# A change to a kernel

A Trainium2 kernel in raw Bass. Each change is traced through the code before it is run; then its result is given, and at the end why.

## The inputs

The reference program's inputs, by name, type and shape:

~~~text
x: float32 [2048, 256]
adj: float32 [2048, 2048]
L0_gnn_weight: float32 [256, 256]
L0_gnn_bias: float32 [256]
L0_gnn_node_w: float32 [256, 1]
L0_gnn_edge_w: float32 [256, 256]
L1_gnn_W_sa: float32 [256, 256]
L1_gnn_a_sa: float32 [1, 512]
L1_gnn_W_gcnb: float32 [256, 256]
L1_gnn_b_gcnb: float32 [256]
L1_gnn_Wa: float32 [1, 512]
L1_gnn_ba: float32 [1]
L1_gnn_Wb: float32 [1, 512]
L1_gnn_bb: float32 [1]
L2_gnn_weight: float32 [256, 256]
L3_gnn_W1: float32 [256, 512]
L3_gnn_b1: float32 [512]
L3_gnn_W2: float32 [512, 512]
L3_gnn_b2: float32 [512]
L3_gnn_W3: float32 [512, 256]
L3_gnn_b3: float32 [256]
~~~

## The kernel

This version passes the check below. Parts that the changes do not touch are left out, as marked.

~~~python
from contextlib import ExitStack
import numpy as np
import concourse.bass as bass
from concourse import mybir
F32 = mybir.dt.float32
F32R = mybir.dt.float32r
BF16 = mybir.dt.bfloat16
F16 = mybir.dt.float16
ALU = mybir.AluOpType
ACT = mybir.ActivationFunctionType
AX_X = mybir.AxisListType.X
RMAX = bass.bass_isa.ReduceOp.max
RADD = bass.bass_isa.ReduceOp.add
HI, LO = 0, 1
class Chain:
    def __init__(self, eng, sem):
        self.eng, self.sem, self.base, self.n = eng, sem, 0, 0
    def link(self, ins):
        ins.then_inc(self.sem, 1)
        self.n += 1
        self.eng.wait_ge(self.sem, self.base + self.n)
    def enter(self, i, per_round):
        self.start, self.per_round = self.base + self.n, per_round
        self.base, self.n = i * per_round + self.start, 0
    def leave(self, rounds):
        assert self.n == self.per_round, (self.n, self.per_round)
        self.base, self.n = self.start + rounds * self.per_round, 0
def wait_from(eng, sem, value):
    if not isinstance(value, int) or value > 0:
        eng.wait_ge(sem, value)
def pause(eng, turns):
    eng.sem_inc(turns, 1)
def tile(tensor, t):
    return tensor[:, bass.ds(t, 1), :].rearrange("p a d -> p (a d)")
def build(nc, x_in, adj_in, w0_in, b0_in, node_in, edge_in, wsa_in, asa_in, wg_in, bg_in,
          wa_in, ba_in, wb_in, bb_in, wl2_in, W1_in, b1_in, W2_in, b2_in, W3_in, b3_in, out):
    N, D = x_in.shape
    HID = W1_in.shape[1]
    P = 128
    T = N // P
    KD = D // P
    KH = HID // P
    CB = 512
    B = N // CB
    TB = CB // P
    HALF = N // 2
    BIG = 9.0e15
    FAR = 1.0e38
    EPS = 1e-5
    SLOPE = 0.01
    XS = 2048.0
    TOP = 16384.0
    RE = 4
    PAIRS = T // 2
    G_BANK = (6, 7, 4, 5)
    AGG_TILES = (4, 3, 3, 2, 2, 2)
    AHEAD = 3
# ... lines 58 to 61 left out
    def w_tiles(w):
        return w.rearrange("(k p) n -> p k n", p=P)
    def vec_row(v):
        return v.rearrange("(a n) -> a n", a=1).to_broadcast([P, v.shape[0]])
    ctx = ExitStack()
    with ctx:
        def sb(stack, name, shape, dt=F32):
            return stack.enter_context(nc.sbuf_tensor(name, shape, dt))
        def pair(stack, name, shape, dt=F32R):
            return [sb(stack, name + n, shape, dt) for n in ("_hi", "_lo")]
        def sem(name):
            return ctx.enter_context(nc.semaphore(name))
        adjT = sb(ctx, "adjT", [P, T, N], BF16)
        x = sb(ctx, "x", [P, T, D])
        ident = sb(ctx, "ident", [P, P])
        identb = sb(ctx, "identb", [P, P], BF16)
# ... lines 78 to 91 left out
        adjf = sb(ctx, "adjf", [P, 2, HALF])
        room = adjf[:, :, :].rearrange("p a b -> p (a b)")
        def in_room(first, *shape):
            flat = room[:, first:first + int(np.prod(shape))]
            return flat.rearrange("p (a b) -> p a b", a=shape[0]) if len(shape) == 2 else flat
# ... lines 97 to 105 left out
        hT = pair(lay0, "hT", [P, KD, N])
        sup = sb(lay0, "sup", [P, T, 2 * D], F32R)
        nl = sb(lay0, "nl", [P, T])
        nst = sb(lay0, "nst", [P, 5])
        hst = pair(lay0, "hst", [P, 2, KD, P])
        pre0 = ExitStack()
        w0x = sb(pre0, "w0x", [P, KD, D + 2])
        we = sb(pre0, "we", [P, KD, D])
        w0s = pair(pre0, "w0s", [P, KD, D + 2])
        wes = pair(pre0, "wes", [P, KD, D])
        xT0 = pair(pre0, "xT0", [P, KD, N])
        pre0.close()
        main0 = ExitStack()
        em = sb(main0, "em", [P, 2, N])
        PT = pair(main0, "PT", [P, T, P])
        adjb = sb(main0, "adjb", [P, N], BF16)
        fill = sb(main0, "fill", [P, N], BF16)
        mx = sb(main0, "mx", [P, 2, 2])
        negm = sb(main0, "negm", [P, 2])
        Z = sb(main0, "Z", [P, 2])
        rowf = sb(main0, "rowf", [P, 2, 3])
        main0.close()
        lay0.close()
        lay123 = ExitStack()
        x16 = sb(lay123, "x16", [P, 2, T, D], F16)
        agg = pair(lay123, "agg", [P, KD, CB])
        lay1 = ExitStack()
        H = pair(lay1, "H", [P, T, D + 2])
        slrow = sb(lay1, "slrow", [P, N])
        ex = sb(lay1, "ex", [P, T, 4])
        vj = sb(lay1, "vj", [P, T, 1])
# ... lines 137 to 167 left out
        F = sb(w3, "F", [P, T, D])
# ... lines 169 to 173 left out
        G = sb(lay23, "G", [P, T + AHEAD, HID])
        lay23.close()
        lay123.close()
        ps = ctx.enter_context(nc.psum_tensor("ps", [P, 8, CB], F32))
        def bank(n, cols=CB):
            return ps[:, n, 0:cols]
        def g16(t, part, c0=0, cols=HID):
            return G[:, t, :].bitcast(F16)[:, part * HID + c0:part * HID + c0 + cols]
        f16 = x16[:, :, :, :].rearrange("p a t d -> p (a t d)").rearrange("p (t c) -> p t c", t=T)
        x_landed = [sem(f"x_landed{c}") for c in range(B)]
        w0_landed, adj_landed = sem("w0_landed"), [sem(f"adj_landed{k}") for k in range(2)]
        bias1_landed = sem("bias1_landed")
        wt1_landed, wt2_landed = sem("wt1_landed"), sem("wt2_landed")
        wh_landed, w3_landed = sem("wh_landed"), sem("w3_landed")
        const_ready = sem("const_ready")
        w_ready = sem("w_ready")
        wp_hi, wp_ready = sem("wp_hi"), sem("wp_ready")
        p0_mm, p0_hi, p0_lo = sem("p0_mm"), sem("p0_hi"), sem("p0_lo")
        node_max, node_gmax, node_neg = sem("node_max"), sem("node_gmax"), sem("node_neg")
        node_exp, node_sum = sem("node_exp"), sem("node_sum")
        h_staged, e_mm, e_read, e_maxed = sem("h_staged"), sem("e_mm"), sem("e_read"), sem("e_maxed")
        adj_cast, adj_tr, adj_ev = sem("adj_cast"), sem("adj_tr"), [sem(f"adj_ev{k}") for k in range(2)]
        fill_ready, exp_done = sem("fill_ready"), sem("exp_done")
        pt_tr, pt_hi, pt_lo = sem("pt_tr"), sem("pt_hi"), sem("pt_lo")
        pv_mm, pv_read, xb_ready, xb_used = sem("pv_mm"), sem("pv_read"), sem("xb_ready"), sem("xb_used")
        y_normed = sem("y_normed")
        var_ready, rstd_ready = sem("var_ready"), sem("rstd_ready")
        turns = sem("turns")
        act_own, dve_own, pool_own = sem("act_own"), sem("dve_own"), sem("pool_own")
        l0_done, l1_done, l2_done = sem("l0_done"), sem("l1_done"), sem("l2_done")
        h1_done, h2_done = sem("h1_done"), sem("h2_done")
        conv_hi, conv_lo = sem("conv_hi"), sem("conv_lo")
        agg_mm, agg_hi, agg_lo = sem("agg_mm"), sem("agg_hi"), sem("agg_lo")
        wlb_ready = sem("wlb_ready")
        p1_mm, p1_hi, p1_lo, ex_ready = sem("p1_mm"), sem("p1_hi"), sem("p1_lo"), sem("ex_ready")
        w_exp, H_ready = sem("w_exp"), sem("H_ready")
        tm_ready, ef_ready, es_lo, e_used = sem("tm_ready"), sem("ef_ready"), sem("es_lo"), sem("e_used")
# ... lines 211 to 219 left out
        CREDITS = {"act": ((h_f, 2), (r_copied, 2), (relu_ready, TB)), "dve": ((h_lo, 2), (y2_ready, 2))}
        block = ctx.enter_context(nc.Block())
        ctx.enter_context(nc.allow_non_contiguous_dma(reason="a few columns of weights and biases"))
        @block.sync
        def _(sp):
            x_tiles = x_in.rearrange("(t p) d -> p t d", p=P)
            for c in range(B):
                sp.dma_start(x[:, TB * c:TB * c + TB, :], x_tiles[:, TB * c:TB * c + TB, :]).then_inc(x_landed[c], 16)
                if c == 0:
                    sp.dma_start(we[:, :, :], w_tiles(edge_in)).then_inc(w0_landed, 16)
                    sp.dma_start(w0x[:, :, 0:D], w_tiles(w0_in)).then_inc(w0_landed, 16)
                    sp.dma_start(w0x[:, :, D:D + 1], w_tiles(node_in)).then_inc(w0_landed, 16)
                    sp.dma_start(brow[:, :], vec_row(b0_in)).then_inc(w0_landed, 16)
            def load_adj(t):
                for k in range(2):
                    wait_from(sp, adj_cast, 2 * (t - 1) + k + 1)
                    sp.dma_start(adjf[:, k, :], adj_in[bass.ds(t * P, P), k * HALF:(k + 1) * HALF]) \
                        .then_inc(adj_landed[k], 16)
            sp.wait_ge(p0_lo, P0_GROUPS)
            load_adj(0)
            with sp.Fori(1, T) as t:
                load_adj(t)
            sp.wait_ge(adj_cast, 2 * T)
            sp.dma_start(wsx[:, :, 0:D], w_tiles(wsa_in)).then_inc(wt1_landed, 16)
            sp.dma_start(arow, asa_in.to_broadcast([P, 2 * D])).then_inc(wt1_landed, 16)
            sp.dma_start(wgx[:, :, 0:D], w_tiles(wg_in)).then_inc(wt1_landed, 16)
            for g, (w, b) in enumerate(((wa_in, ba_in), (wb_in, bb_in))):
                cols = w.rearrange("a (s k p) -> p s k a", s=2, p=P)
                sp.dma_start(wgx[:, :, D + g:D + g + 1], cols[:, 0, :, :]).then_inc(wt1_landed, 16)
                sp.dma_start(wsx[:, :, D + 2 + g:D + 3 + g], cols[:, 1, :, :]).then_inc(wt1_landed, 16)
            sp.wait_ge(l0_done, 4)
            for g, b in enumerate((ba_in, bb_in)):
                sp.dma_start(bab[:, 0, g:g + 1], vec_row(b)).then_inc(bias1_landed, 16)
            sp.dma_start(brow[:, :], vec_row(bg_in)).then_inc(bias1_landed, 16)
            sp.wait_ge(H_ready, 2)
            sp.dma_start(wlf[:, :, :], w_tiles(wl2_in)).then_inc(wt2_landed, 16)
            sp.wait_ge(l1_done, 4)
# ... lines 257 to 264 left out
            with sp.Fori(0, T // 2) as i:
                for u in range(2):
                    sp.wait_ge(y_normed, 3 * T + 2 * i + u + 1)
                    sp.dma_start(out[bass.ds((2 * i + u) * P, P), :], ob[:, u, :]).then_inc(o_stored[u], 16)
            for u in range(2):
                sp.wait_ge(o_stored[u], 16 * (T // 2))
        @block.gpsimd
        def _(pool):
# ... lines 273 to 281 left out
            def norm_factor(m, u):
                pool.wait_ge(var_ready, m + 1)
                own.link(nc.gpsimd.tensor_tensor(rstd[:, u, 0:1], mv[:, u, 1:2], epsc[:, :], ALU.add))
                nc.gpsimd.tensor_tensor(rstd[:, u, 1:2], rstd[:, u, 0:1], mhalf[:, 0:1], ALU.pow) \
                    .then_inc(rstd_ready, 1)
            def stage_h(t, u):
                wait_from(pool, e_mm, 2 * (t - 1))
                for part in (HI, LO):
                    nc.gpsimd.tensor_copy(hst[part][:, u, :, :],
                                          hT[part][:, :, bass.ds(t * P, P)].bitcast(F32)).then_inc(h_staged, 1)
            def bias_x(t, u, before=0):
                wait_from(pool, xb_used, before + t)
                nc.gpsimd.tensor_tensor(xb[:, u, :], tile(x, t), brow[:, :], ALU.add).then_inc(xb_ready, 1)
            pool.wait_ge(w0_landed, 64)
            for c in range(B):
# ... lines 297 to 320 left out
            for t in range(T):
                nc.gpsimd.tensor_scalar(x16[:, HI, t, :], x[:, t, :], XS, None, ALU.mult).then_inc(conv_hi, 1)
            pool.wait_ge(w_ready, 2)
            for part in (HI, LO):
# ... lines 325 to 363 left out
        def _(pe):
            mm = nc.tensor.matmul
            def project(to, s, cols, w, width, tiles=None):
                tiles = tiles or range(KD)
                for k in tiles:
                    for a, b in ((HI, HI), (HI, LO), (LO, HI)):
                        ins = mm(to, s[a][:, k, cols], w[b][:, k, 0:width],
                                 start=(k == 0 and (a, b) == (HI, HI)),
                                 stop=(k == tiles[-1] and a == LO))
                return ins
            pe.wait_ge(const_ready, 3)
            for n in range(P0_GROUPS):
# ... lines 376 to 384 left out
                elif n < 4 * B:
# ... lines 386 to 389 left out
                    for k in range(KD):
                        for p, q in ((HI, HI), (HI, LO), (LO, HI)):
                            ins = mm(bank(to), wes[p][:, k, o * P:(o + 1) * P], xT0[q][:, k, b * CB:(b + 1) * CB],
                                     start=(k == 0 and (p, q) == (HI, HI)), stop=(k == KD - 1 and p == LO))
                else:
                    t = n - 4 * B
                    ins = project(bank(to, D + 2), xT0, slice(t * P, (t + 1) * P), w0s, D + 2)
                ins.then_inc(p0_mm, 1)
            def scores(t, u, banks):
                pe.wait_ge(h_staged, 2 * (t + 1))
                for c in banks:
                    if c % 2 == 0:
                        wait_from(pe, e_read, 2 * (t - 1) + c // 2 + 1)
                    for k in range(KD):
                        for p, q in ((HI, HI), (HI, LO), (LO, HI)):
                            ins = mm(bank(c), hst[p][:, u, k, :], hT[q][:, k, c * CB:(c + 1) * CB],
                                     start=(k == 0 and (p, q) == (HI, HI)), stop=(k == KD - 1 and p == LO))
                    if c % 2:
                        ins.then_inc(e_mm, 1)
            def adj_transpose(t, k):
                pe.wait_ge(adj_cast, 2 * t + k + 1)
                wait_from(pe, adj_ev[1 - k], t + k)
                to = ps[:, 6, :].bitcast(BF16)
                for j in range(T // 2):
                    c = k * HALF + j * P
                    ins = nc.tensor.transpose(to[:, j * P:(j + 1) * P], adjb[:, c:c + P], identb[:, :])
                ins.then_inc(adj_tr, 1)
            def weighted(t, u, between=lambda: None, after=lambda: None):
                def turn(g):
                    n = t * TB + g
                    if g == 0:
                        pe.wait_ge(exp_done, t + 1)
                    wait_from(pe, pt_lo, n - 1)
                    for j in range(4):
                        jt = 4 * g + j
                        ins = nc.tensor.transpose(ps[:, 4 + g % 2, j * P:(j + 1) * P],
                                                  em[:, u, jt * P:(jt + 1) * P], ident[:, :])
                    ins.then_inc(pt_tr, 1)
                def times(g):
                    pe.wait_ge(pt_lo, t * TB + g + 1)
                    if g == 0:
                        wait_from(pe, pv_read, t)
                    for j in range(4):
                        jt = 4 * g + j
                        for part in ((HI, LO) if jt == 0 else (LO, HI)):
                            if part == HI:
                                ins = mm(bank(7), PT[HI][:, jt, :], sup[:, jt, :], start=(jt == 0),
                                         stop=(jt == T - 1))
                            else:
                                ins = mm(bank(7, D), PT[LO][:, jt, :], sup[:, jt, 0:D], start=False, stop=False,
                                         skip_group_check=True)
                    return ins
                turn(0)
                turn(1)
                between()
                times(0)
                turn(2)
                times(1)
                turn(3)
                times(2)
                after()
                times(3).then_inc(pv_mm, 1)
            def round0(t, u):
                if isinstance(t, int) and t == 0:
                    scores(t, u, range(B))
                    adj_transpose(t, 0)
                    adj_transpose(t, 1)
                    return
                scores(t, u, range(B - 1))
                def between():
                    scores(t, u, (B - 1,))
                    adj_transpose(t, 0)
                weighted(t - 1, 1 - u, between, lambda: adj_transpose(t, 1))
            round0(0, 0)
            round0(1, 1)
            with pe.Fori(0, T // 2 - 1) as i:
                for u in range(2):
                    round0(2 * i + 2 + u, u)
            weighted(T - 1, 1)
            pe.drain().then_inc(l0_done, 1)
            pe.wait_ge(l0_done, 4)
            for n in range(P1_GROUPS):
                if n >= 4:
                    pe.wait_ge(p1_hi, n - 3)
                    pe.wait_ge(p1_lo, min(n - 3, P1_SPLITS))
                to = n % 4
                if n < 2 * B:
                    b, f = n // KD, n % KD
                    for k in range(TB):
                        ins = nc.tensor.transpose(ps[:, to, k * P:(k + 1) * P],
                                                  x[:, b * TB + k, f * P:(f + 1) * P], ident[:, :])
                elif n < P1_SPLITS:
# ... lines 482 to 494 left out
                ins.then_inc(p1_mm, 1)
            def aggregate_tiles(layer, b, f, jts, diag=False):
                for jt in jts:
                    if jt == 0:
# ... lines 499 to 513 left out
                    if jt == T - 1:
                        ins.then_inc(agg_mm, 1)
            def aggregate(layer, b, f, diag=False):
                aggregate_tiles(layer, b, f, range(T), diag)
            def attend(b, pair):
                pe.wait_ge(es_lo, b * PAIRS + pair + 1)
                if pair == 0:
                    wait_from(pe, z_ready, b * TB)
                for jt in (2 * pair, 2 * pair + 1):
                    for k in range(TB):
                        for p, q in ((HI, HI), (HI, LO), (LO, HI)):
                            ins = mm(bank(k, D + 2), es[p][:, jt % RE, k * P:(k + 1) * P], H[q][:, jt, :],
                                     start=(jt == 0 and (p, q) == (HI, HI)), stop=(jt == T - 1 and p == LO))
                ins.then_inc(e_used, 1)
            def neighbours(b):
                pe.wait_ge(agg_lo, (b + 1) * KD)
                for k in range(TB):
                    project(bank(G_BANK[k], D + 2), agg, slice(k * P, (k + 1) * P), wgs, D + 2).then_inc(g_mm, 1)
            def block1(b):
                first = 0
                wait_from(pe, g_ev, b * TB)
                for pair in range(PAIRS):
                    if pair < len(AGG_TILES):
                        for jt in range(first, first + AGG_TILES[pair]):
                            for f in range(KD):
                                aggregate_tiles(0, b, f, (jt,))
                        first += AGG_TILES[pair]
                    attend(b, pair)
                    if pair == len(AGG_TILES) - 1:
                        neighbours(b)
            pe.wait_ge(H_ready, 2)
            block1(0)
            with pe.Fori(1, B) as b:
                block1(b)
            pe.drain().then_inc(l1_done, 1)
            def out2(b):
                pe.wait_ge(w_ready, 3)
                for k in range(TB):
                    if k == 0:
                        pe.wait_ge(agg_lo, (B + b + 1) * KD)
                    pe.wait_ge(relu_ready, TB + (b - 1) * TB + k + 1)
                    project(bank(k, D), agg, slice(k * P, (k + 1) * P), wls, D).then_inc(o2_mm, 1)
            for jt in range(T):
                for f in range(KD):
                    aggregate_tiles(1, 0, f, (jt,), diag=True)
            with pe.Fori(1, B) as b:
                aggregate(1, b, 0, diag=True)
                out2(b - 1)
                aggregate(1, b, 1, diag=True)
            out2(B - 1)
            pe.drain().then_inc(l2_done, 1)
            def hidden1(b):
                pe.wait_ge(agg_lo, (2 * B + b + 1) * KD)
                for o in range(KH):
                    pe.wait_ge(h_f, 2 + b * KH + o - 1)
                    for k in range(KD):
                        for p, q in ((HI, HI), (HI, LO), (LO, HI)):
                            ins = mm(bank(o % 2), W1s[p][:, k, o * P:(o + 1) * P], agg[q][:, k, :],
                                     start=(k == 0 and (p, q) == (HI, HI)), stop=(k == KD - 1 and p == LO))
                    ins.then_inc(h_mm, 1)
            def rows(b, ws, width):
                for k in range(TB):
                    n = b * TB + k
                    pe.wait_ge(r_copied, 2 + n - 1)
                    for o in range(KH):
                        if k == 0:
                            pe.wait_ge(h_lo, 2 + b * KH + o + 1)
                        for p, q in ((HI, HI), (HI, LO), (LO, HI)):
                            ins = mm(bank(2 + k % 2, width), hh[p][:, o, k * P:(k + 1) * P], ws[q][:, o, :],
                                     start=(o == 0 and (p, q) == (HI, HI)), stop=(o == KH - 1 and p == LO))
                    ins.then_inc(r_mm, 1)
# ... lines 585 to 596 left out
            def hidden2(b, o):
                pe.wait_ge(h_f, 2 + (B + b - 1) * KH + o + 1)
                for jt in range(T):
                    for part in (HI, LO):
                        ins = mm(bank(4 + o), g16(jt, part, o * P, P), adjT[:, jt, bass.ds(b * CB, CB)],
                                 start=(jt == 0 and part == HI), stop=(jt == T - 1 and part == LO))
                ins.then_inc(h_mm, 1)
# ... lines 604 to 619 left out
            def out3(t, u):
                wait_from(pe, o3_read, t - 1)
                for jt in range(T):
                    if isinstance(t, int) and t == 0:
                        pe.wait_ge(c3_lo, T + jt + 1)
                    ins = mm(bank(u), adjT[:, jt, bass.ds(t * P, P)], f16[:, jt, :], start=(jt == 0),
                             stop=(jt == T - 1))
                ins.then_inc(o3_mm, 1)
            out3(0, 0)
            out3(1, 1)
            with pe.Fori(1, T // 2) as i:
                for u in range(2):
                    out3(2 * i + u, u)
        @block.scalar
        def _(act):
            own = Chain(act, act_own)
            for s, n in CREDITS["act"]:
                act.sem_inc(s, n)
            run = nc.scalar.activation
            for n in range(P0_GROUPS):
                act.wait_ge(p0_mm, n + 1)
                b, f, t = n // KD % B, n % KD, n - 4 * B
                to = (xT0[HI][:, f, b * CB:(b + 1) * CB] if n < 2 * B else
                      hT[HI][:, f, b * CB:(b + 1) * CB] if n < 4 * B else sup[:, t, 0:D])
                run(to, bank(4 + n % 4, CB if n < 4 * B else D), ACT.Copy).then_inc(p0_hi, 1)
            def cast(t):
                for k in range(2):
                    act.wait_ge(adj_landed[k], 16 * (t + 1))
                    wait_from(act, adj_tr, 2 * (t - 1) + k + 1)
                    wait_from(act, fill_ready, t)
                    run(adjb[:, k * HALF:(k + 1) * HALF], adjf[:, k, :], ACT.Copy,
                        accum_out=tile(deg, t)[:, k:k + 1]).then_inc(adj_cast, 1)
            def pt_high(t, g):
                act.wait_ge(pt_tr, t * TB + g + 1)
                run(PT[HI][:, 4 * g:4 * g + 4, :], bank(4 + g % 2).rearrange("p (a b) -> p a b", b=P), ACT.Copy) \
                    .then_inc(pt_hi, 1)
            def round0(t, u, more=True):
                if not (isinstance(t, int) and t == 0):
                    for g in range(4):
                        pt_high(t - 1, g)
                act.wait_ge(e_maxed, t + 1)
                wait_from(act, pv_read, t - 1)
                run(em[:, u, :], em[:, u, :], ACT.Exp, bias=negm[:, u:u + 1], accum_out=Z[:, u:u + 1]) \
                    .then_inc(exp_done, 1)
                act.wait_ge(adj_tr, 2 * t + 2)
                run(adjT[:, T // 2:T, bass.ds(t * P, P)],
                    ps[:, 6, :].bitcast(BF16).rearrange("p (a b) -> p a b", b=P), ACT.Copy).then_inc(adj_ev[1], 1)
                if more:
                    cast(t + 1)
            cast(0)
            act.wait_ge(node_neg, 1)
            run(nl[:, :], nl[:, :], ACT.Exp, bias=nst[:, 2:3], accum_out=nst[:, 3:4]).then_inc(node_exp, 1)
            round0(0, 0)
            round0(1, 1)
            with act.Fori(1, T // 2 - 1) as i:
                for u in range(2):
                    round0(2 * i + u, u)
            round0(T - 2, 0)
            round0(T - 1, 1, more=False)
            for g in range(4):
                pt_high(T - 1, g)
            act.drain().then_inc(l0_done, 1)
            act.wait_ge(l0_done, 4)
            for n in range(P1_GROUPS):
                act.wait_ge(p1_mm, n + 1)
                b, f, t = n // KD, n % KD, n - 2 * B
                if n < 2 * B:
                    run(xT1[HI][:, f, b * CB:(b + 1) * CB], bank(n % 4), ACT.Copy).then_inc(p1_hi, 1)
                elif n < P1_SPLITS:
                    own.link(run(vj[:, t, :], ps[:, n % 4, D:D + 1], ACT.Exp, scale=-SLOPE))
                    run(H[HI][:, t, 0:D], bank(n % 4, D), ACT.Copy, scale=vj[:, t, :]).then_inc(p1_hi, 1)
                else:
                    b = n - P1_SPLITS
                    run(slrow[:, b * CB:(b + 1) * CB], bank(n % 4), ACT.Copy).then_inc(p1_hi, 1)
            run(H[HI][:, :, D:D + 1], vj[:, :, :], ACT.Copy).then_inc(H_ready, 1)
            act.wait_ge(ex_ready, 1)
            run(wi[:, :], ex[:, :, 1], ACT.Exp, scale=SLOPE).then_inc(w_exp, 1)
            def agg_high(layer, b, f):
                act.wait_ge(agg_mm, (layer * B + b) * KD + f + 1)
                run(agg[HI][:, f, :], bank(4 + f), ACT.Copy, scale=1.0 / XS).then_inc(agg_hi, 1)
            def edge_exp(b, pair):
                n, s = b * PAIRS + pair, slice(2 * pair % RE, 2 * pair % RE + 2)
                act.wait_ge(tm_ready, 2 * (n + 1))
                wait_from(act, e_used, n + 1 - RE // 2)
                run(es[HI][:, s, :], tm[:, s, :], ACT.Exp, scale=SLOPE - 1.0)
                wait_from(act, es_lo, n + 1 - RE // 2)
                run(ef[:, s, :], tm[:, s, :], ACT.Exp, scale=SLOPE - 1.0).then_inc(ef_ready, 1)
            def gates(b):
                act.wait_ge(g_ev, (b + 1) * TB)
                run(gate[:, :, :], gate[:, :, :], ACT.Tanh, scale=0.5).then_inc(gate_tanh, 1)
            def gated(b):
                act.wait_ge(gate_ready, b + 1)
                for k in range(TB):
                    run(g4[:, k, :], g4[:, k, :], ACT.Copy, scale=gate[:, k, 1:2]).then_inc(gated_ready, 1)
            def sigmoid(b, k):
                m = b * TB + k
                act.wait_ge(z_ready, m + 1)
                own.link(run(z[:, k, :], z[:, k, :], ACT.Tanh, scale=0.5))
                act.wait_ge(y_normed, T + m - 1)
                run(y[:, k % 2, :], z[:, k, :], ACT.Copy, scale=0.5, bias=0.5).then_inc(sig_ready, 1)
            def block1(b):
                for pair in range(2, PAIRS):
                    if not (isinstance(b, int) and b == 0) and pair - 2 < TB:
                        sigmoid(b - 1, pair - 2)
                    edge_exp(b, pair)
                    if pair == 6:
                        for f in range(KD):
                            agg_high(0, b, f)
                gates(b)
                if not (isinstance(b, int) and b == B - 1):
                    edge_exp(b + 1, 0)
                gated(b)
                if not (isinstance(b, int) and b == B - 1):
                    edge_exp(b + 1, 1)
# ... lines 734 to 742 left out
            def conv_high(layer, t, scale):
                if t >= T - TB:
                    act.wait_ge(y_normed, layer * T + t + 1)
                run(x16[:, HI, t, :], x[:, t, :], ACT.Copy, scale=scale).then_inc(conv_hi, 1)
            act.wait_ge(agg_mm, B * KD)
            act.wait_ge(dsc_ready, 1)
# ... lines 749 to 753 left out
            def relu2(b, tiles=range(TB)):
                for k in tiles:
                    n = b * TB + k
                    act.wait_ge(o2_mm, n + 1)
                    act.wait_ge(y2_ready, 2 + n - 1)
                    run(xb[:, k % 2, :], bank(k, D), ACT.Relu, scale=dinv[:, bass.ds(n, 1)]).then_inc(relu_ready, 1)
            agg_high(1, 0, 0)
            with act.Fori(1, B) as b:
# ... lines 762 to 773 left out
            for f, s in ((W1f[:, :, :], W1s), (W2f, W2s)):
                run(s[HI][:, :, :], f, ACT.Copy).then_inc(wp_hi, 1)
            act.drain().then_inc(l2_done, 1)
            act.wait_ge(l2_done, 4)
            act.wait_ge(wh_landed, 80)
            def hidden(b, o, frm, bias, scale):
                n = b * KH + o
                act.wait_ge(h_mm, n + 1)
                run(hh[HI][:, o, :], bank(frm), ACT.Relu, bias=bias[:, o:o + 1], scale=scale)
                act.wait_ge(h_lo, 2 + n - 1)
                run(hf[:, o % 2, :], bank(frm), ACT.Relu, bias=bias[:, o:o + 1], scale=scale).then_inc(h_f, 1)
            def rows(b, to, first, width):
                for k in range(TB):
                    act.wait_ge(r_mm, b * TB + k + 1)
                    run(tile(to, b * TB + k + first), bank(2 + k % 2, width), ACT.Copy).then_inc(r_copied, 1)
            def mid(b):
                for o in range(KH):
                    hidden(b, o, o % 2, b1c, 1.0)
                rows(b, G, AHEAD, HID)
# ... lines 793 to 801 left out
            for t in range(T):
                wait_from(act, c3_lo, t - AHEAD + 1)
                run(g16(t, HI), G[:, t + AHEAD, :], ACT.Copy, scale=g1[:, 2:3]).then_inc(c3_hi, 1)
            act.wait_ge(h1_done, 4)
            for o in range(KH):
# ... lines 807 to 814 left out
            for t in range(T):
                run(f16[:, t, 0:D], F[:, t, :], ACT.Copy, scale=g1[:, 2:3]).then_inc(c3_hi, 1)
        @block.vector
        def _(dve):
# ... lines 819 to 822 left out
            def split(full, parts):
                own.link(nc.vector.tensor_copy(parts[HI][:, :, :], full))
                own.link(tt(parts[LO][:, :, :], full, parts[HI][:, :, :].bitcast(F32), ALU.subtract))
            def low(to, frm, high):
                return tt(to, frm, high.bitcast(F32), ALU.subtract)
            def normed(m, u, to):
                dve.wait_ge(rstd_ready, m + 1)
                ts(to, y[:, u, :], mv[:, u, 0:1], rstd[:, u, 1:2], ALU.subtract, ALU.mult).then_inc(y_normed, 1)
            def y_free(m):
                dve.wait_ge(y_normed, m - 1)
            def moments(u):
                own.link(nc.vector.bn_stats(stats[:, u, :], y[:, u, :]))
                pause(dve, turns)
                nc.vector.bn_aggr(mv[:, u, :], stats[:, u, :]).then_inc(var_ready, 1)
            dve.wait_ge(w0_landed, 64)
            dve.wait_ge(const_ready, 3)
# ... lines 839 to 841 left out
            for n in range(P0_GROUPS):
# ... lines 843 to 848 left out
                else:
                    own.link(nc.vector.tensor_copy(nl[:, t:t + 1], ps[:, 4 + n % 4, D:D + 1]))
                    low(sup[:, t, D:2 * D], bank(4 + n % 4, D), sup[:, t, 0:D]).then_inc(p0_lo, 1)
            nc.vector.reduce_max(nst[:, 0:1], nl[:, :], AX_X).then_inc(node_max, 1)
            dve.wait_ge(node_gmax, 1)
            ts(nst[:, 2:3], nst[:, 1:2], -1.0, None, ALU.mult).then_inc(node_neg, 1)
            def masked_max(t, u, h):
                dve.wait_ge(e_mm, 2 * t + h + 1)
                wait_from(dve, pv_mm, t - 1)
                pause(dve, turns)
                banks = ps[:, 2 * h:2 * h + 2, :].rearrange("p a b -> p (a b)")
                cols = slice(h * HALF, (h + 1) * HALF)
                nc.vector.tensor_tensor_reduce(out=em[:, u, cols], in0=banks, in1=fill[:, cols], scale=1.0,
                                               scalar=-3.0e38, op0=ALU.add, op1=ALU.max,
                                               accum_out=mx[:, u, h:h + 1]).then_inc(e_read, 1)
            def pt_low(t, g):
                dve.wait_ge(pt_hi, t * TB + g + 1)
                c = slice(4 * g, 4 * g + 4)
                low(PT[LO][:, c, :], bank(4 + g % 2).rearrange("p (a b) -> p a b", b=P), PT[HI][:, c, :]) \
                    .then_inc(pt_lo, 1)
            def final0(t, u):
                dve.wait_ge(exp_done, t + 1)
                own.link(ts(rowf[:, u, 0:1], negm[:, u:u + 1], BIG / 2, nl[:, bass.ds(t, 1)], ALU.is_lt, ALU.mult))
                own.link(nc.vector.reciprocal(rowf[:, u, 1:2], Z[:, u:u + 1]))
                own.link(tt(rowf[:, u, 2:3], rowf[:, u, 0:1], rowf[:, u, 1:2], ALU.mult))
                dve.wait_ge(pv_mm, t + 1)
                dve.wait_ge(xb_ready, t + 1)
                stt(y[:, u, :], bank(7, D), rowf[:, u, 2:3], xb[:, u, :], ALU.mult, ALU.add).then_inc(xb_used, 1)
                dve.wait_ge(xb_used, t + 1)
                stt(y[:, u, :], ps[:, 7, D:2 * D], rowf[:, u, 2:3], y[:, u, :], ALU.mult, ALU.add) \
                    .then_inc(pv_read, 1)
                dve.wait_ge(pv_read, t + 1)
                moments(u)
            def round0(t, u):
                first = isinstance(t, int) and t == 0
                if not (isinstance(t, int) and t < 2):
                    normed(t - 2, u, tile(x, t - 2))
                dve.wait_ge(adj_cast, 2 * t + 2)
                ts(fill[:, :], adjb[:, :], -1.0, BIG, ALU.add, ALU.mult).then_inc(fill_ready, 1)
                dve.wait_ge(fill_ready, t + 1)
                masked_max(t, u, 0)
                if not first:
                    pt_low(t - 1, 0)
                    pt_low(t - 1, 1)
                masked_max(t, u, 1)
                dve.wait_ge(e_read, 2 * t + 2)
                ts(negm[:, u:u + 1], mx[:, u, 0:1], mx[:, u, 1:2], -1.0, ALU.max, ALU.mult).then_inc(e_maxed, 1)
                if not first:
                    pt_low(t - 1, 2)
                dve.wait_ge(adj_tr, 2 * t + 1)
                nc.vector.tensor_copy(adjT[:, 0:T // 2, bass.ds(t * P, P)],
                                      ps[:, 6, :].bitcast(BF16).rearrange("p (a b) -> p a b", b=P)) \
                    .then_inc(adj_ev[0], 1)
                if not first:
                    pt_low(t - 1, 3)
                    final0(t - 1, 1 - u)
            LINKS0 = 4
            round0(0, 0)
            dve.wait_ge(node_sum, 1)
            own.link(nc.vector.reciprocal(nst[:, 3:4], nst[:, 4:5]))
            own.link(ts(nl[:, :], nl[:, :], nst[:, 3:4], None, ALU.mult))
            round0(1, 1)
            with dve.Fori(0, T // 2 - 1) as i:
                own.enter(i, 2 * LINKS0)
                for u in range(2):
                    round0(2 * i + 2 + u, u)
            own.leave(T // 2 - 1)
            normed(T - 2, 0, x[:, T - 2, :])
# ... lines 917 to 919 left out
            for k in range(KD):
                for g, c in ((0, D), (1, 0)):
                    own.link(nc.vector.tensor_tensor_reduce(
                        out=scr, in0=wsx[:, k, 0:D], in1=arow[:, c:c + D], scale=1.0, scalar=0.0,
                        op0=ALU.mult, op1=ALU.add, accum_out=wsx[:, k, D + g:D + g + 1]))
            final0(T - 1, 1)
            normed(T - 1, 1, x[:, T - 1, :])
# ... lines 927 to 935 left out
            for n in range(2 * B, P1_SPLITS):
# ... lines 937 to 939 left out
                stt(H[LO][:, t, 0:D], bank(n % 4, D), vj[:, t, :], H[HI][:, t, 0:D].bitcast(F32),
                    ALU.mult, ALU.subtract).then_inc(p1_lo, 1)
                dve.wait_ge(conv_hi, t + 1)
                stt(x16[:, LO, t, :], x[:, t, :], XS, x16[:, HI, t, :], ALU.mult, ALU.subtract) \
# ... lines 944 to 952 left out
            dve.wait_ge(dinv_ready, 1)
            ts(dsc[:, :], dinv[:, :], XS, None, ALU.mult).then_inc(dsc_ready, 1)
            dve.wait_ge(w_exp, 1)
            own.link(ts(wi[:, :], wi[:, :], EPS, None, ALU.mult))
            dve.wait_ge(p1_mm, P1_GROUPS)
            dve.wait_ge(p1_hi, P1_GROUPS)
            def agg_low(layer, b, f):
                dve.wait_ge(agg_hi, (layer * B + b) * KD + f + 1)
                stt(agg[LO][:, f, :], bank(4 + f), 1.0 / XS, agg[HI][:, f, :].bitcast(F32),
                    ALU.mult, ALU.subtract).then_inc(agg_lo, 1)
            def edge_scores(b, pair):
                j0 = 2 * pair
                own.link(ts(nb[:, :, :], adjT[:, j0:j0 + 2, bass.ds(b * CB, CB)], -1.0, -FAR, ALU.add, ALU.mult))
                wait_from(dve, ef_ready, b * PAIRS + pair + 1 - RE // 2)
                for jt in (j0, j0 + 1):
                    stt(tm[:, jt % RE, :], slrow[:, bass.ds(b * CB, CB)], ex[:, jt, 0:1], nb[:, jt % 2, :],
                        ALU.add, ALU.max).then_inc(tm_ready, 1)
                dve.wait_ge(tm_ready, 2 * (b * PAIRS + pair + 1))
            def edge_low(b, pair):
                n, s = b * PAIRS + pair, slice(2 * pair % RE, 2 * pair % RE + 2)
                dve.wait_ge(ef_ready, n + 1)
                wait_from(dve, e_used, n + 1 - RE // 2)
                low(es[LO][:, s, :], ef[:, s, :], es[HI][:, s, :]).then_inc(es_lo, 1)
            def neighbours(b):
                for k in range(TB):
                    n = b * TB + k
                    dve.wait_ge(g_mm, n + 1)
                    own.link(tt(g4[:, k, :], bank(G_BANK[k], D), brow[:, :], ALU.add))
                    tt(gate[:, k, :], ps[:, G_BANK[k], D:D + 2], tile(ex, n)[:, 2:4], ALU.add).then_inc(g_ev, 1)
            def make_gates(b):
                dve.wait_ge(gate_tanh, b + 1)
                ts(gate[:, :, :], gate[:, :, :], 0.5, 0.5, ALU.mult, ALU.add).then_inc(gate_ready, 1)
            def joined(b):
                dve.wait_ge(e_used, (b + 1) * PAIRS)
# ... lines 987 to 998 left out
            def residual(b, k):
                n = b * TB + k
                dve.wait_ge(sig_ready, n + 1)
                own.link(tt(y[:, k % 2, :], y[:, k % 2, :], tile(x, n), ALU.add))
                moments(k % 2)
                if k:
                    normed(T + n - 1, (k - 1) % 2, tile(x, n - 1))
                if k == TB - 1:
                    normed(T + n, k % 2, tile(x, n))
            LINKS1 = PAIRS + TB + 3 + 2 * TB
            def block1(b):
                last = isinstance(b, int) and b == B - 1
                for pair in range(2, PAIRS):
                    edge_scores(b, pair)
                    if pair > 2:
                        edge_low(b, pair - 1)
                    if not (isinstance(b, int) and b == 0) and pair - 2 < TB:
                        residual(b - 1, pair - 2)
                    if pair == 6:
                        for f in range(KD):
                            agg_low(0, b, f)
                neighbours(b)
                edge_low(b, PAIRS - 1)
                if not last:
                    edge_scores(b + 1, 0)
                make_gates(b)
                if last:
                    for t in range(4):
                        conv_low(1, t, dsc[:, t:t + 1])
                else:
                    edge_low(b + 1, 0)
                joined(b)
                if not last:
                    edge_scores(b + 1, 1)
                    edge_low(b + 1, 1)
            def conv_low(layer, t, scale):
                dve.wait_ge(conv_hi, layer * T + t + 1)
                stt(x16[:, LO, t, :], x[:, t, :], scale, x16[:, HI, t, :], ALU.mult, ALU.subtract) \
                    .then_inc(conv_lo, 1)
            edge_scores(0, 0)
            edge_scores(0, 1)
            edge_low(0, 0)
            edge_low(0, 1)
            block1(0)
            with dve.Fori(1, B - 1) as b:
                own.enter(b - 1, LINKS1)
                block1(b)
            own.leave(B - 2)
            block1(B - 1)
            for k in range(TB):
                conv_low(1, 4 + 2 * k, dsc[:, 4 + 2 * k:5 + 2 * k])
                conv_low(1, 5 + 2 * k, dsc[:, 5 + 2 * k:6 + 2 * k])
                residual(B - 1, k)
            for t in range(T - TB, T):
                conv_low(1, t, dsc[:, t:t + 1])
            dve.drain().then_inc(l1_done, 1)
            dve.wait_ge(l1_done, 4)
            dve.wait_ge(wt2_landed, 16)
            own.link(nc.vector.tensor_copy(wls[HI][:, :, :], wlf[:, :, :]))
            low(wls[LO][:, :, :], wlf[:, :, :], wls[HI][:, :, :]).then_inc(w_ready, 1)
            def block2(b, between=lambda k: None):
                for k in range(TB):
                    n = b * TB + k
# ... lines 1062 to 1064 left out
                    y_free(2 * T + n)
                    tt(y[:, k % 2, :], xb[:, k % 2, :], tile(x, n), ALU.add).then_inc(y2_ready, 1)
                    dve.wait_ge(y2_ready, 2 + n + 1)
                    moments(k % 2)
# ... lines 1069 to 1087 left out
            def hidden_low(b):
                for o in range(KH):
                    dve.wait_ge(h_f, 2 + b * KH + o + 1)
                    low(hh[LO][:, o, :], hf[:, o % 2, :], hh[HI][:, o, :]).then_inc(h_lo, 1)
            def rows_max(b, of, ahead, first=0):
                for k in range(TB):
                    n = b * TB + k
                    dve.wait_ge(r_copied, 2 + n + 1)
                    nc.vector.tensor_reduce(gm[:, bass.ds(n - first, 1)], tile(of, n - first + ahead), AX_X,
                                            ALU.max, apply_absolute_value=True).then_inc(r_maxed, 1)
            def scales(n):
                nc.vector.reduce_max(g1[:, 0:1], gm[:, :], AX_X).then_inc(tmax_ready, 1)
                dve.wait_ge(gmax_ready, n)
                own.link(ts(g1[:, 3:4], g1[:, 1:2], 1e-30, 1.0 / TOP, ALU.max, ALU.mult))
                nc.vector.reciprocal(g1[:, 2:3], g1[:, 3:4]).then_inc(scale_ready, 1)
            agg_low(2, 0, 0)
            with dve.Fori(1, B) as b:
# ... lines 1105 to 1130 left out
            def final3(t, u):
                y_free(3 * T + t)
                dve.wait_ge(o3_mm, t + 1)
                dve.wait_ge(xb_ready, T + t + 1)
                stt(y[:, u, :], bank(u, D), g1[:, 3:4], xb[:, u, :], ALU.mult, ALU.add).then_inc(xb_used, 1)
                dve.wait_ge(xb_used, T + t + 1)
                stt(y[:, u, :], ps[:, u, D:2 * D], g1[:, 3:4], y[:, u, :], ALU.mult, ALU.add).then_inc(o3_read, 1)
                dve.wait_ge(o3_read, t + 1)
                moments(u)
            def store3(t, u, stored):
                wait_from(dve, o_stored[u], 16 * stored)
                normed(3 * T + t, u, ob[:, u, :])
# ... lines 1143 to 1145 left out
            def pair3(i):
                final3(2 * i, 0)
                store3(2 * i - 1, 1, i - 1)
                final3(2 * i + 1, 1)
                store3(2 * i, 0, i)
# ... lines 1151 to 1157 left out
_INS = ['x', 'adj', 'L0_gnn_weight', 'L0_gnn_bias', 'L0_gnn_node_w', 'L0_gnn_edge_w', 'L1_gnn_W_sa', 'L1_gnn_a_sa',
        'L1_gnn_W_gcnb', 'L1_gnn_b_gcnb', 'L1_gnn_Wa', 'L1_gnn_ba', 'L1_gnn_Wb', 'L1_gnn_bb', 'L2_gnn_weight',
        'L3_gnn_W1', 'L3_gnn_b1', 'L3_gnn_W2', 'L3_gnn_b2', 'L3_gnn_W3', 'L3_gnn_b3']
def kernel(**inputs):
    import concourse.bacc as bacc
    from concourse.bass_utils import run_bass_kernel_spmd
    nc = bacc.Bacc("TRN2", target_bir_lowering=False, num_devices=1)
    arrays, args = {}, []
    for name in _INS:
        a = np.ascontiguousarray(inputs[name])
        arrays[f"in_{name}"] = a
        args.append(nc.dram_tensor(f"in_{name}", a.shape, mybir.dt.from_np(a.dtype), kind="ExternalInput").ap())
    out = nc.dram_tensor("out", inputs["x"].shape, F32, kind="ExternalOutput").ap()
    build(nc, *args, out)
    return run_bass_kernel_spmd(nc, [arrays], core_ids=[0]).results[0]["out"]
~~~

## The check

Each version is built for the chip and then run in the instruction-level simulator with its race detector on. The run must end, and the outputs must be finite and agree with the reference within bounds. A version can fail by a data race, a semaphore race, a deadlock, NaN or inf, wrong values, a read of memory that it has not written, or a refusal by the build. The simulator fills memory that was never written with NaN and refuses most reads of bytes that still belong to an earlier tile. The race detector takes semaphore waits and drains, with what follows from them, as order. Queue order serves between TensorE's matmuls and transposes, except in the row-tile case below; on another engine it does not order a compute instruction's write after an earlier compute instruction's read, whatever the distance. It also counts as data races, when nothing orders them, two engines on one PSUM bank and 32-partition quadrant, reads included; two matmuls from different row tiles of one tiling mode into one bank and quadrant; and two Pool instructions in which different Q7 cores both read or both write the same 16 partitions, the cores being counted from each operand's start partition. A wait on an engine's compute instruction covers its earlier compute instructions. Most reads of SBUF or PSUM bytes last written under another tensor's name are refused, padding included.

## Change 1, to the kernel above

~~~diff
--- before.py
+++ after.py
@@ -118,7 +118,7 @@
         main0 = ExitStack()
         em = sb(main0, "em", [P, 2, N])
         PT = pair(main0, "PT", [P, T, P])
-        adjb = sb(main0, "adjb", [P, N], BF16)
+        adjb = sb(main0, "adjb", [P, 2, N], BF16)
         fill = sb(main0, "fill", [P, N], BF16)
         mx = sb(main0, "mx", [P, 2, 2])
         negm = sb(main0, "negm", [P, 2])
@@ -192,7 +192,7 @@
         node_max, node_gmax, node_neg = sem("node_max"), sem("node_gmax"), sem("node_neg")
         node_exp, node_sum = sem("node_exp"), sem("node_sum")
         h_staged, e_mm, e_read, e_maxed = sem("h_staged"), sem("e_mm"), sem("e_read"), sem("e_maxed")
-        adj_cast, adj_tr, adj_ev = sem("adj_cast"), sem("adj_tr"), [sem(f"adj_ev{k}") for k in range(2)]
+        adj_cast, adjT_landed = sem("adj_cast"), [sem(f"adjT_landed{u}") for u in range(2)]
         fill_ready, exp_done = sem("fill_ready"), sem("exp_done")
         pt_tr, pt_hi, pt_lo = sem("pt_tr"), sem("pt_hi"), sem("pt_lo")
         pv_mm, pv_read, xb_ready, xb_used = sem("pv_mm"), sem("pv_read"), sem("xb_ready"), sem("xb_used")
@@ -235,10 +235,18 @@
                     wait_from(sp, adj_cast, 2 * (t - 1) + k + 1)
                     sp.dma_start(adjf[:, k, :], adj_in[bass.ds(t * P, P), k * HALF:(k + 1) * HALF]) \
                         .then_inc(adj_landed[k], 16)
+            def transpose_adj(t, u):
+                sp.wait_ge(adj_cast, 2 * t + 2)
+                sp.dma_start_transpose(adjT[:, :, bass.ds(t * P, P)], adjb[:, u, :]).then_inc(adjT_landed[u], 16)
             sp.wait_ge(p0_lo, P0_GROUPS)
             load_adj(0)
-            with sp.Fori(1, T) as t:
-                load_adj(t)
+            load_adj(1)
+            transpose_adj(0, 0)
+            with sp.Fori(0, T // 2 - 1) as i:
+                for u in range(2):
+                    load_adj(2 * i + 2 + u)
+                    transpose_adj(2 * i + 1 + u, 1 - u)
+            transpose_adj(T - 1, 1)
             sp.wait_ge(adj_cast, 2 * T)
             sp.dma_start(wsx[:, :, 0:D], w_tiles(wsa_in)).then_inc(wt1_landed, 16)
             sp.dma_start(arow, asa_in.to_broadcast([P, 2 * D])).then_inc(wt1_landed, 16)
@@ -406,15 +414,7 @@
                                      start=(k == 0 and (p, q) == (HI, HI)), stop=(k == KD - 1 and p == LO))
                     if c % 2:
                         ins.then_inc(e_mm, 1)
-            def adj_transpose(t, k):
-                pe.wait_ge(adj_cast, 2 * t + k + 1)
-                wait_from(pe, adj_ev[1 - k], t + k)
-                to = ps[:, 6, :].bitcast(BF16)
-                for j in range(T // 2):
-                    c = k * HALF + j * P
-                    ins = nc.tensor.transpose(to[:, j * P:(j + 1) * P], adjb[:, c:c + P], identb[:, :])
-                ins.then_inc(adj_tr, 1)
-            def weighted(t, u, between=lambda: None, after=lambda: None):
+            def weighted(t, u, between=lambda: None):
                 def turn(g):
                     n = t * TB + g
                     if g == 0:
@@ -447,19 +447,13 @@
                 times(1)
                 turn(3)
                 times(2)
-                after()
                 times(3).then_inc(pv_mm, 1)
             def round0(t, u):
                 if isinstance(t, int) and t == 0:
                     scores(t, u, range(B))
-                    adj_transpose(t, 0)
-                    adj_transpose(t, 1)
                     return
                 scores(t, u, range(B - 1))
-                def between():
-                    scores(t, u, (B - 1,))
-                    adj_transpose(t, 0)
-                weighted(t - 1, 1 - u, between, lambda: adj_transpose(t, 1))
+                weighted(t - 1, 1 - u, lambda: scores(t, u, (B - 1,)))
             round0(0, 0)
             round0(1, 1)
             with pe.Fori(0, T // 2 - 1) as i:
@@ -542,6 +536,8 @@
                     if pair == len(AGG_TILES) - 1:
                         neighbours(b)
             pe.wait_ge(H_ready, 2)
+            for u in range(2):
+                pe.wait_ge(adjT_landed[u], 8 * T)
             block1(0)
             with pe.Fori(1, B) as b:
                 block1(b)
@@ -642,18 +638,18 @@
                 to = (xT0[HI][:, f, b * CB:(b + 1) * CB] if n < 2 * B else
                       hT[HI][:, f, b * CB:(b + 1) * CB] if n < 4 * B else sup[:, t, 0:D])
                 run(to, bank(4 + n % 4, CB if n < 4 * B else D), ACT.Copy).then_inc(p0_hi, 1)
-            def cast(t):
+            def cast(t, u, used):
+                wait_from(act, adjT_landed[u], 16 * used)
+                wait_from(act, fill_ready, t - 1)
                 for k in range(2):
                     act.wait_ge(adj_landed[k], 16 * (t + 1))
-                    wait_from(act, adj_tr, 2 * (t - 1) + k + 1)
-                    wait_from(act, fill_ready, t)
-                    run(adjb[:, k * HALF:(k + 1) * HALF], adjf[:, k, :], ACT.Copy,
+                    run(adjb[:, u, k * HALF:(k + 1) * HALF], adjf[:, k, :], ACT.Copy,
                         accum_out=tile(deg, t)[:, k:k + 1]).then_inc(adj_cast, 1)
             def pt_high(t, g):
                 act.wait_ge(pt_tr, t * TB + g + 1)
                 run(PT[HI][:, 4 * g:4 * g + 4, :], bank(4 + g % 2).rearrange("p (a b) -> p a b", b=P), ACT.Copy) \
                     .then_inc(pt_hi, 1)
-            def round0(t, u, more=True):
+            def round0(t, u, used):
                 if not (isinstance(t, int) and t == 0):
                     for g in range(4):
                         pt_high(t - 1, g)
@@ -661,21 +657,18 @@
                 wait_from(act, pv_read, t - 1)
                 run(em[:, u, :], em[:, u, :], ACT.Exp, bias=negm[:, u:u + 1], accum_out=Z[:, u:u + 1]) \
                     .then_inc(exp_done, 1)
-                act.wait_ge(adj_tr, 2 * t + 2)
-                run(adjT[:, T // 2:T, bass.ds(t * P, P)],
-                    ps[:, 6, :].bitcast(BF16).rearrange("p (a b) -> p a b", b=P), ACT.Copy).then_inc(adj_ev[1], 1)
-                if more:
-                    cast(t + 1)
-            cast(0)
+                if used is not None:
+                    cast(t + 1, 1 - u, used)
+            cast(0, 0, 0)
             act.wait_ge(node_neg, 1)
             run(nl[:, :], nl[:, :], ACT.Exp, bias=nst[:, 2:3], accum_out=nst[:, 3:4]).then_inc(node_exp, 1)
-            round0(0, 0)
-            round0(1, 1)
+            round0(0, 0, 0)
+            round0(1, 1, 1)
             with act.Fori(1, T // 2 - 1) as i:
                 for u in range(2):
-                    round0(2 * i + u, u)
-            round0(T - 2, 0)
-            round0(T - 1, 1, more=False)
+                    round0(2 * i + u, u, i + u)
+            round0(T - 2, 0, T // 2 - 1)
+            round0(T - 1, 1, None)
             for g in range(4):
                 pt_high(T - 1, g)
             act.drain().then_inc(l0_done, 1)
@@ -884,7 +877,7 @@
                 if not (isinstance(t, int) and t < 2):
                     normed(t - 2, u, tile(x, t - 2))
                 dve.wait_ge(adj_cast, 2 * t + 2)
-                ts(fill[:, :], adjb[:, :], -1.0, BIG, ALU.add, ALU.mult).then_inc(fill_ready, 1)
+                ts(fill[:, :], adjb[:, u, :], -1.0, BIG, ALU.add, ALU.mult).then_inc(fill_ready, 1)
                 dve.wait_ge(fill_ready, t + 1)
                 masked_max(t, u, 0)
                 if not first:
@@ -895,10 +888,6 @@
                 ts(negm[:, u:u + 1], mx[:, u, 0:1], mx[:, u, 1:2], -1.0, ALU.max, ALU.mult).then_inc(e_maxed, 1)
                 if not first:
                     pt_low(t - 1, 2)
-                dve.wait_ge(adj_tr, 2 * t + 1)
-                nc.vector.tensor_copy(adjT[:, 0:T // 2, bass.ds(t * P, P)],
-                                      ps[:, 6, :].bitcast(BF16).rearrange("p (a b) -> p a b", b=P)) \
-                    .then_inc(adj_ev[0], 1)
                 if not first:
                     pt_low(t - 1, 3)
                     final0(t - 1, 1 - u)
@@ -1035,6 +1024,8 @@
                 dve.wait_ge(conv_hi, layer * T + t + 1)
                 stt(x16[:, LO, t, :], x[:, t, :], scale, x16[:, HI, t, :], ALU.mult, ALU.subtract) \
                     .then_inc(conv_lo, 1)
+            for u in range(2):
+                dve.wait_ge(adjT_landed[u], 8 * T)
             edge_scores(0, 0)
             edge_scores(0, 1)
             edge_low(0, 0)
~~~

### Trace

1. The hunks in order.
- `adjb` becomes `[P, 2, N]`, BF16: 8192 bytes a partition, was 4096; `fill`, `mx`, `negm`, `Z`, `rowf` move up.
- `adj_tr` and `adj_ev` go; `adjT_landed[0..1]` come.
- SP: `transpose_adj` moves `adjb[:, u, :]` into `adjT[:, :, t*P..]` by DMA; the load loop is unrolled by two.
- PE: `adj_transpose` and its bank 6 use go; `weighted` loses `after`.
- PE: two waits of 8*T before `block1(0)`.
- ACT: `cast(t, u, used)` with new waits; `round0` loses its bank 6 copy.
- DVE: `fill` reads slot u; the bank 6 copy goes; two waits of 8*T before `edge_scores(0, 0)`.

2. Sizes. `AGG_TILES` sums to 16 and all `T` tiles are aggregated in block1, so T=16, N=2048, B=4. `aggregate` is called for f=0 and 1, so KD=2 and D=256. HALF=1024.

3. Space. Does main0 now exceed what was allocated there? pre0: 2064+2048+4128+4096+32768 = 45104. main0: 16384+16384+8192+4096+16+8+8+24 = 45112. The new peak of this phase is 8 bytes above the old, before padding. The visible rest is adjT 65536, x 16384, ident 512, identb 256, adjf 8192, and lay0 32768+32768+64+20+4096 = 69716. With main0 that is 205708 of about 212992. Lines 78 to 91 hold further small buffers, so the whole total cannot be formed; but pre0 already fitted, and 8 more bytes are unlikely to break it.

4. Operand legality. Source `[128, 2048]` BF16 in SBUF, destination `[128, 16, 128]` BF16 in SBUF, issued from SP. The Trainium skill's DMA page wants HWDGE, 2-byte dtype, an SBUF destination, a partition count that is a multiple of 16, and 32-byte alignment. A column step of t*256 bytes keeps 32-byte alignment if adjT's base has it. Whether the builder accepts the three-dimensional destination with a register offset is not shown; the intended result `adjT[p, a, i] = adjb[i, a*128+p]` equals the old transposes. All transposes come from SP, so there is one transposing stream.

5. SP and ACT by hand. SP: load 0, load 1 (half k waits `adj_cast` k+1), transpose 0 (wait 2). i=0: load 2 (waits 3, 4), transpose 1 slot 1 (wait 4), load 3 (waits 5, 6), transpose 2 slot 0 (wait 6). Last trip i=6: load 14, transpose 13, load 15, transpose 14; then transpose 15. Each tile occurs once.
ACT: cast 0; `round0(0,0,0)` casts 1 into slot 1, no wait needed on a fresh slot; `round0(1,1,1)` casts 2 into slot 0 after `adjT_landed[0]` >= 16, tile 0. i=3, u=1: t=7 casts 8 after slot 0 reaches 64, tiles 0, 2, 4, 6. `round0(14,0,7)` casts 15 after slot 1 reaches 112, tiles 1 to 13.
Is there a cycle? Cast 3 needs transpose 1, which follows load 2, and load 2 needs only cast 1. Cast 15 needs transpose 13, which needs cast 13 and sits after load 14, which also needs only cast 13. No cycle.

6. Can increments of two transposes mix on one semaphore? Tile t+2 is transposed only after its cast, and that cast waited for the full increment of tile t. At most one transpose per semaphore is in flight; the final 8*T=128 is 8*16. This closes.

7. Reuse of adjb against DVE: `cast(t)` waits `fill_ready` t-1, so fill of tile t-2, which read the same slot, is complete. Reuse of adjf: `load_adj` still waits `adj_cast`. Both close.

8. Waits lost with the removed blocks. Does exp or DVE lean on `adj_tr`? `em[:, u]` is rewritten after `pv_mm` t-1, which covers the PE reads of tile t-2. Z is rewritten after `pv_read` t-1, hence after `final0(t-2)`. PT[HI] is rewritten after `pt_tr`, a PE increment later than `times` of the tile before. DVE's y reuse is covered by its wait on `fill_ready`, issued after `normed`. Bank 6 loses all its accesses in this loop. Nothing is left hanging.

9. Start of main0: the wider adjb lies over xT0_lo. The first cast is after ACT has waited for every `p0_mm`, and `adj_landed` comes after `sp.wait_ge(p0_lo, P0_GROUPS)`. Ordered.

10. End of main0: who waits for the last reads of adjb? Transposes 14 and 15 are DMA reads of slots 0 and 1. Cast 15 waited only for tile 13, and no cast 16 exists. The `l0_done` drains of PE, ACT and DVE do not wait for an SP DMA. Before the change PE itself was the reader, so its drain closed adjb; now the first waits for 128 are PE's after the whole P1 loop and DVE's before `edge_scores`.
Between `l0_done` and those waits, layer 1 writes memory that overlays lay0 and main0: xT1, H, slrow, and the split weights.

11. Do those writes reach adjb? Offsets from the common base, without padding: adjb is at 69716+32768 = 102484 to 110676. lay123: x16 16384, agg 8192, H 33024, slrow 8192, ex 256, vj 64, ending at 66112. H and slrow are below adjb. Lines 137 to 167 are left out and place the rest.
xT1 holds hi and lo of `[P, KD, N]`, 32768 bytes by its use. If the gate weights `wgs` (4128) and `wi` (64) precede it, it spans about 70304 to 103072, already over adjb's start. With the split `wsx` weights, about 4 KiB, also ahead, it ends near 107 KiB in decimal thousands. Overlap is probable but not settled by printed lines.

12. Could another edge order it? ACT runs `run(xT1[HI]...)` after `l0_done` and `p1_mm`. PE waits `adjT_landed` only later. `wt1_landed` belongs to later DMAs on SP's queue, and no printed line waits for it. Pool's lines are left out in part, and the diff adds no wait there. No printed edge runs from transpose 14 or 15 to the xT1 writes. That in practice the DMA finishes long before is not an order.

13. The tensors of the attention phase (tm, nb, es, ef) are written after DVE's 128 waits, or after `tm_ready` that follows from them, so they are safe. adjT's own reads by PE and DVE are covered by the same waits.

14. Weighing. The double buffer, the counts and the semaphores hold throughout the loop. The open fault is the tail: the last two transposes read adjb with no printed edge ordering them before layer 1's first writes into the overlaid region. Its certainty hangs on a left-out layout, which by size probably reaches adjb. A refusal of the transpose's form is a smaller possibility. The forecast is a data race between the DMA read of adjb and a layer 1 preparation write, with a pass if those tensors lie clear of it.

Verdict before the run: it fails with a data race (chance of passing: 42 in 100).

### Result

The version passed the check. It also gave the right result on a Trainium2 chip.

## Why change 1 passed

A near version failed with a semaphore race:

~~~text
SemaphoreRace: Activation (I-3835) waits for semaphore $129 adjT_landed >= 16, which can be met by SP (I-68) (incremented it to 16) and also by SP (I-107) (incremented it to 32): on hardware the wait may pass after either.
~~~

From that version to this one:

~~~diff
--- before.py
+++ after.py
@@ -193,5 +193,5 @@
         node_exp, node_sum = sem("node_exp"), sem("node_sum")
         h_staged, e_mm, e_read, e_maxed = sem("h_staged"), sem("e_mm"), sem("e_read"), sem("e_maxed")
-        adj_cast, adjT_landed = sem("adj_cast"), sem("adjT_landed")
+        adj_cast, adjT_landed = sem("adj_cast"), [sem(f"adjT_landed{u}") for u in range(2)]
         fill_ready, exp_done = sem("fill_ready"), sem("exp_done")
         pt_tr, pt_hi, pt_lo = sem("pt_tr"), sem("pt_hi"), sem("pt_lo")
@@ -238,5 +238,5 @@
             def transpose_adj(t, u):
                 sp.wait_ge(adj_cast, 2 * t + 2)
-                sp.dma_start_transpose(adjT[:, :, bass.ds(t * P, P)], adjb[:, u, :]).then_inc(adjT_landed, 16)
+                sp.dma_start_transpose(adjT[:, :, bass.ds(t * P, P)], adjb[:, u, :]).then_inc(adjT_landed[u], 16)
             sp.wait_ge(p0_lo, P0_GROUPS)
             load_adj(0)
@@ -537,5 +537,6 @@
                         neighbours(b)
             pe.wait_ge(H_ready, 2)
-            pe.wait_ge(adjT_landed, 16 * T)
+            for u in range(2):
+                pe.wait_ge(adjT_landed[u], 8 * T)
             block1(0)
             with pe.Fori(1, B) as b:
@@ -638,6 +639,6 @@
                       hT[HI][:, f, b * CB:(b + 1) * CB] if n < 4 * B else sup[:, t, 0:D])
                 run(to, bank(4 + n % 4, CB if n < 4 * B else D), ACT.Copy).then_inc(p0_hi, 1)
-            def cast(t, u):
-                wait_from(act, adjT_landed, 16 * (t - 1))
+            def cast(t, u, used):
+                wait_from(act, adjT_landed[u], 16 * used)
                 wait_from(act, fill_ready, t - 1)
                 for k in range(2):
@@ -649,5 +650,5 @@
                 run(PT[HI][:, 4 * g:4 * g + 4, :], bank(4 + g % 2).rearrange("p (a b) -> p a b", b=P), ACT.Copy) \
                     .then_inc(pt_hi, 1)
-            def round0(t, u, more=True):
+            def round0(t, u, used):
                 if not (isinstance(t, int) and t == 0):
                     for g in range(4):
@@ -657,16 +658,16 @@
                 run(em[:, u, :], em[:, u, :], ACT.Exp, bias=negm[:, u:u + 1], accum_out=Z[:, u:u + 1]) \
                     .then_inc(exp_done, 1)
-                if more:
-                    cast(t + 1, 1 - u)
-            cast(0, 0)
+                if used is not None:
+                    cast(t + 1, 1 - u, used)
+            cast(0, 0, 0)
             act.wait_ge(node_neg, 1)
             run(nl[:, :], nl[:, :], ACT.Exp, bias=nst[:, 2:3], accum_out=nst[:, 3:4]).then_inc(node_exp, 1)
-            round0(0, 0)
-            round0(1, 1)
+            round0(0, 0, 0)
+            round0(1, 1, 1)
             with act.Fori(1, T // 2 - 1) as i:
                 for u in range(2):
-                    round0(2 * i + u, u)
-            round0(T - 2, 0)
-            round0(T - 1, 1, more=False)
+                    round0(2 * i + u, u, i + u)
+            round0(T - 2, 0, T // 2 - 1)
+            round0(T - 1, 1, None)
             for g in range(4):
                 pt_high(T - 1, g)
@@ -1024,5 +1025,6 @@
                 stt(x16[:, LO, t, :], x[:, t, :], scale, x16[:, HI, t, :], ALU.mult, ALU.subtract) \
                     .then_inc(conv_lo, 1)
-            dve.wait_ge(adjT_landed, 16 * T)
+            for u in range(2):
+                dve.wait_ge(adjT_landed[u], 8 * T)
             edge_scores(0, 0)
             edge_scores(0, 1)
~~~

The easiest place to break is the reuse of an `adjb` slot. `cast(t, u, used)` overwrites `adjb[:, u, ...]`, which the DMA transpose of tile t-2 reads. `wait_from(act, adjT_landed[u], 16 * used)` guards it: with one semaphore per slot, cast 2 waits for 16 on `adjT_landed[0]`, to which only tile 0 has added by then. Tile 2's transpose needs `adj_cast` 6, so it follows cast 2. At most one transpose per semaphore is in flight.

The near version had one `adjT_landed`, and its cast 2 waited for 16. Transpose 1 is issued after `sp.wait_ge(adj_cast, 4)`, which does not need transpose 0 to have landed. The message says that the Activation wait can be met by I-68 or I-107, likely transposes 0 and 1. The rule is in the message, and the Trainium skill's DMA page agrees: engines finish independently, so two in-flight DMAs on one semaphore can fill each other's count. Cast 2 could then overwrite slot 0 under transpose 0. The near version on a chip: not run.

The final waits, `8 * T` = 128 on each semaphore, cover eight transposes per slot before `adjT` is read.

The trace in hindsight. Steps 5 and 6 reached the real cause and their counts hold. The forecast went wrong at step 14. Step 10 is right that no printed edge orders transposes 14 and 15 before layer 1's first writes, and step 11 made an overlap "probable" by supposing that `wgs`, `wi` and a split `wsx` come before xT1. No printed line gives that order. The printed lay123 and lay1 tensors end at 66112; 32768 for xT1 placed next gives 98880, below the start of `adjb` at 102484 in the trace's own sum, padding aside. So the printed sizes alone did not reach `adjb`; step 14 ranked a guessed overlap above the guard that step 6 had closed. The clean run reports no such race; whether the layout or an unprinted order does it is not shown. The passing version still has no printed wait there.

To carry over. When a DMA replaces an engine's reads of a double-buffered tile, check that no two in-flight DMAs share a semaphore whose partial count is waited on. For a suspected overlap, add up the printed tensors, and leave it unsettled where left-out lines place the rest.
